# A change to a kernel

A Trainium2 kernel in Tile for eight cores. Each change is traced through the code before it is run; then its result is given, and at the end why.

## The inputs

From the reference program:

~~~python
kernel_name = 'mk_seq_preln_d1_jaxref_r8_8495e8'
~~~

The reference program's inputs, by name, type and shape, before any split over the cores:

~~~text
L0_attn_x: bfloat16 [4, 1024, 256]
L0_attn_z: bfloat16 [4, 256, 256]
L0_attn_W_bc: bfloat16 [128, 256]
L0_attn_W_dt: bfloat16 [256, 64]
L0_attn_b_dt: bfloat16 [256]
L0_attn_A_log: bfloat16 [256, 32]
L0_attn_D_param: bfloat16 [256]
L0_ffn_conv_w: bfloat16 [256, 2]
L0_ffn_Wq: bfloat16 [256, 128]
L0_ffn_Wk: bfloat16 [256, 128]
L0_ffn_Wv: bfloat16 [256, 256]
L0_ffn_Wg: bfloat16 [256, 256]
L0_ffn_router_w: bfloat16 [16, 16, 2]
L0_ffn_Wout: bfloat16 [256, 256]
~~~

## The kernel

This version passes the check below.

~~~python
import math
from contextlib import ExitStack
import concourse.bass as bass
from concourse import mybir
from concourse.libnrt import (
    PhysicalAddress,
    get_dma_mask_from_physical,
    logical_to_physical_core_id,
)
F32 = mybir.dt.float32
BF = mybir.dt.bfloat16
HF = mybir.dt.float16
OP = mybir.AluOpType
ACT = mybir.ActivationFunctionType
AX = mybir.AxisListType
ENG = mybir.EngineType
GROUPS = [list(range(8))]
EPS = 1e-5
NG = 32
KC = 6
def input_shard_spec():
    return {
        "L0_attn_x": (("core_a", "core_b"), None, None),
        "L0_attn_W_dt": ("hbm", None),
        "L0_attn_b_dt": ("hbm",),
        "L0_attn_A_log": ("hbm", None),
        "L0_attn_D_param": ("hbm",),
    }
def kernel(tc, ins, outs):
    nc = tc.nc
    V, S, G, T = nc.vector, nc.scalar, nc.gpsimd, nc.tensor
    out = outs[0]
    x = ins["L0_attn_x"]
    with ExitStack() as st:
        P = st.enter_context(tc.tile_pool(name="cst", bufs=1))
        PS = st.enter_context(tc.tile_pool(name="ps", bufs=1, space=bass.MemoryType.PSUM))
        early = st.enter_context(ExitStack())
        F = early.enter_context(tc.tile_pool(name="front", bufs=1))
        L = early.enter_context(tc.tile_pool(name="loop", bufs=3))
        psf = st.enter_context(ExitStack())
        PF = psf.enter_context(tc.tile_pool(name="psf", bufs=1, space=bass.MemoryType.PSUM))
        st.enter_context(tc.manual_schedule(engines={ENG.PE, ENG.Activation, ENG.DVE, ENG.Pool, ENG.SP}))
        def bank(i, name, dt=F32):
            return (PS if i < 4 else PF).tile([128, 512 if dt == F32 else 1024], dt, name=name, tag=f"b{i}")
        yrecv = P.tile([128, 8, 128], F32, name="yrecv")
        PIECES = ((0, 2), (2, 3), (3, 4))
        evs = [P.tile([128, 8, 256 * (b - a)], BF, name=f"ev{a}") for a, b in PIECES]
        S.preload_act_table_set("natural_log_exp_and_others")
        xb = P.tile([128, 8, 256], BF, name="xb")
        xr = x[0].rearrange("(c p) d -> p c d", p=128)
        wbc = F.tile([128, 256], BF, name="wbc")
        wdt = F.tile([128, 64], BF, name="wdt")
        alog = F.tile([128, 32], BF, name="alog")
        bdr = F.tile([128, 2, 128], BF, name="bdr")
        nc.sync.dma_start(out=wbc[:], in_=ins["L0_attn_W_bc"][:, :])
        nc.scalar.dma_start(out=wdt[:], in_=ins["L0_attn_W_dt"][:, :])
        for j in range(4):
            (nc.sync if j % 2 == 0 else nc.scalar).dma_start(
                out=xb[:, 2 * j : 2 * j + 2], in_=xr[:, 2 * j : 2 * j + 2]
            )
        nc.scalar.dma_start(
            out=bdr[:, 0], in_=ins["L0_attn_b_dt"][:].unsqueeze(0).broadcast_to([128, 128])
        )
        nc.sync.dma_start(
            out=alog[:], in_=ins["L0_attn_A_log"][:, :]
        )
        nc.sync.dma_start(
            out=bdr[:, 1], in_=ins["L0_attn_D_param"][:].unsqueeze(0).broadcast_to([128, 128])
        )
        idb = F.tile([128, 128], BF, name="idb")
        idf = P.tile([128, 128], F32, name="idf")
        zer = F.tile([128, 512], HF, name="zer")
        G.memset(zer[:], 0.0)
        for t in (idb, idf):
            G.memset(t[:], 0.0)
            G.affine_select(
                out=t[:], in_=t[:], compare_op=OP.not_equal, fill=1.0, base=0,
                pattern=[[-1, 128]], channel_multiplier=1,
            )
        eps = P.tile([128, 1], F32, name="eps")
        G.memset(eps[:], EPS)
        off = (V.partition_id() % 2) * 128
        off_g = (G.partition_id() % 2) * 128
        idh = P.tile([128, 128], HF, name="idh")
        V.tensor_copy(out=idh[:], in_=idb[:])
        ktr = [F.tile([128, 1024], HF, name=f"kt{i}") for i in range(4)]
        for t in ktr:
            G.memset(t[:, 0:1], 0.0)
        wsum = F.tile([128, 1], F32, name="wsum")
        V.tensor_reduce(out=wsum[:], in_=wbc[:], axis=AX.X, op=OP.add)
        V.tensor_scalar(out=wsum[:], in0=wsum[:], scalar1=1.0 / 256, scalar2=None, op0=OP.mult)
        wcf = F.tile([128, 256], F32, name="wcf")
        V.tensor_scalar(out=wcf[:], in0=wbc[:], scalar1=wsum[:], scalar2=None, op0=OP.subtract)
        warm = bank(7, "warm")
        def spin(n):
            for _ in range(n):
                T.matmul(warm[:], zer[:, 0:128], zer[:], start=True, stop=True)
        spin(5)
        pw = bank(6, "pw", BF)
        pc = bank(4, "pc")
        pt = bank(5, "pt")
        T.transpose(pw[0:64, 0:128], wdt[:], idb[:])
        spin(1)
        wdtT = F.tile([64, 128], F32, name="wdtT")
        V.tensor_copy(out=wdtT[:], in_=pw[0:64, 0:128])
        for k in range(2):
            T.transpose(pt[:, 128 * k : 128 * k + 128], wcf[:, 128 * k : 128 * k + 128], idf[:])
        for k in range(2):
            T.matmul(
                pc[:, 128 * k : 128 * k + 128], wcf[0:64, 128 * k : 128 * k + 128], wdtT[:],
                start=True, stop=True,
            )
        wall = F.tile([128, 2, 2, 192], HF, name="wall")
        ptv = pt[:, 0:256].rearrange("p (k n) -> p k n", k=2)[:, :, 64:128]
        pcv = pc[:, 0:256].rearrange("p (k n) -> p k n", k=2)
        S.copy(out=wall[:, 0, :, 128:192], in_=ptv)
        S.copy(out=wall[:, 0, :, 0:128], in_=pcv)
        st6 = F.tile([128, 8, 6], F32, name="st6")
        mv = F.tile([128, 8, 2], F32, name="mv")
        v8 = F.tile([128, 8], F32, name="v8")
        lv = F.tile([128, 8], F32, name="lv")
        rstd = P.tile([128, 8], F32, name="rstd")
        r2 = F.tile([128, 8], F32, name="r2")
        std = F.tile([128, 8], F32, name="std")
        nmean = F.tile([128, 8], F32, name="nmean")
        def stats(cs):
            for c in cs:
                V.bn_stats(out=st6[:, c], in_=xb[:, c])
                if c:
                    V.bn_aggr(out=mv[:, c - 1], in_=st6[:, c - 1])
        stats((0, 1, 2, 3, 4))
        V.tensor_tensor(out=wall[:, 1, :, 0:128], in0=pcv, in1=wall[:, 0, :, 0:128], op=OP.subtract)
        V.tensor_tensor(out=wall[:, 1, :, 128:192], in0=ptv, in1=wall[:, 0, :, 128:192], op=OP.subtract)
        stats((5, 6, 7))
        V.bn_aggr(out=mv[:, 7], in_=st6[:, 7])
        V.tensor_scalar(out=v8[:], in0=mv[:, :, 1], scalar1=EPS, scalar2=None, op0=OP.add)
        V.tensor_scalar(out=nmean[:], in0=mv[:, :, 0], scalar1=-1.0, scalar2=None, op0=OP.mult)
        xT = F.tile([128, 2, 1024], BF, name="xT")
        for j in range(4):
            pk = PS.tile([128, 2, 512], BF, name=f"pk{j}", tag=f"b{j}")
            for c in (2 * j, 2 * j + 1):
                for k in range(2):
                    T.transpose(
                        pk[:, k, 128 * (c % 2) : 128 * (c % 2) + 128], xb[:, c, 128 * k : 128 * k + 128], idb[:]
                    )
            S.copy(out=xT[:, :, 256 * j : 256 * j + 256], in_=pk[:, :, 0:256])
            if j == 1:
                aneg = P.tile([128, 32], F32, name="aneg")
                S.activation(aneg[:], alog[:], ACT.Exp)
                S.mul(out=aneg[:], in_=aneg[:], mul=-1.0)
        S.activation(lv[:], v8[:], ACT.Ln)
        S.activation(rstd[:], lv[:], ACT.Exp, scale=-0.5)
        S.activation(r2[:], lv[:], ACT.Exp, scale=-1.0)
        S.preload_act_table(ACT.Softplus)
        pd = [bank((4, 5, 6, 7)[i], f"pd{i}") for i in range(4)]
        def pdv(c):
            return pd[c // 2][:, 128 * (c % 2) : 128 * (c % 2) + 128]
        def by_position(o, c, lo, hi):
            n = 0
            for a in range(2):
                for k in range(2):
                    T.matmul(
                        o, xT[:, k, 128 * c : 128 * c + 128], wall[:, a, k, lo:hi],
                        start=(n == 0), stop=(n == 3), skip_group_check=True,
                    )
                    n += 1
        for c in range(8):
            by_position(pdv(c), c, 0, 128)
        bct = F.tile([128, 8, 64], F32, name="bct")
        pbc = bank(0, "pbc")
        for c in range(8):
            by_position(pbc[:, 64 * c : 64 * c + 64], c, 128, 192)
        dtT = F.tile([128, 1024], F32, name="dtT")
        zd = F.tile([128, 8, 128], F32, name="zd")
        d32 = F.tile([128, 8, 128], F32, name="d32")
        xcr = F.tile([128, 8, 128], F32, name="xcr")
        duh = F.tile([128, 8, 128], HF, name="duh")
        cth = F.tile([128, 8, 32], HF, name="cth")
        ctT = F.tile([32, 1024], HF, name="ctT")
        dBs, dCs = {}, {}
        def diag(ds, g, col, n, name):
            ds[g] = L.tile([128, n, 128], HF, name=name)
            G.affine_select(
                out=ds[g][:], in_=bct[:, 0:n, col : col + 1].broadcast_to([128, n, 128]), compare_op=OP.is_equal,
                fill=0.0, base=0, pattern=[[0, n], [-1, 128]], channel_multiplier=1,
            )
        def diag_b(g):
            diag(dBs, g, g, 8, "dB")
        def diag_c(g):
            diag(dCs, g, 32 + g, KC, "dC")
        def centre(eng, off, c):
            eng.tensor_scalar(
                out=xcr[:, c], in0=xb[:, c, bass.ds(off, 128)], scalar1=nmean[:, c : c + 1],
                scalar2=r2[:, c : c + 1], op0=OP.add, op1=OP.mult,
            )
        ptd = [bank(2 + h, f"ptd{h}") for h in range(2)]
        for h in range(2):
            for c in range(4 * h, 4 * h + 4):
                V.scalar_tensor_tensor(
                    out=zd[:, c], in0=pdv(c), scalar=rstd[:, c : c + 1], in1=bdr[:, 0],
                    op0=OP.mult, op1=OP.add,
                )
            S.activation(d32[:, 4 * h : 4 * h + 4], zd[:, 4 * h : 4 * h + 4], ACT.Softplus)
            if h == 0:
                S.copy(out=bct[:], in_=pbc[:].rearrange("p (c n) -> p c n", c=8))
            for c in range(4):
                T.transpose(ptd[h][:, 128 * c : 128 * c + 128], d32[:, 4 * h + c], idf[:])
        S.preload_act_table(ACT.Exp)
        for c in range(6):
            centre(G, off_g, c)
        diag_b(0)
        diag_b(1)
        for c in range(6, 8):
            centre(V, off, c)
        V.tensor_copy(out=cth[:], in_=bct[:, :, 32:64])
        pct = bank(1, "pct", HF)
        for c in range(8):
            T.transpose(pct[0:32, 128 * c : 128 * c + 128], cth[:, c], idh[:])
        for h in range(2):
            cs = slice(4 * h, 4 * h + 4)
            V.tensor_tensor(out=duh[:, cs], in0=d32[:, cs], in1=xcr[:, cs], op=OP.mult)
        V.tensor_copy(out=ctT[:], in_=pct[0:32, :])
        psf.close()
        psw = st.enter_context(ExitStack())
        PW = psw.enter_context(
            tc.tile_pool(name="psw", bufs=2, space=bass.MemoryType.PSUM, reuse_waits="tile")
        )
        cbs, ats, wps, zs, kTs = {}, {}, {}, {}, {}
        def load_c(g):
            a = 128 * KC if g < NG - 1 else 0
            cbs[g] = L.tile([128, 1024 - a], HF, name="cb" if a else "cl", bufs=4 if a else 1)
            nc.sync.dma_start(
                out=cbs[g][:], in_=ctT[g : g + 1, a:1024].unsqueeze(1).broadcast_to([1, 128, 1024 - a])
            )
        def decay(g):
            ats[g] = L.tile([128, 1024], HF, name="at")
            S.activation(ats[g][:], dtT[:], ACT.Exp, scale=aneg[:, g : g + 1])
        def inject(g):
            wps[g] = PW.tile([128, 1024], F32, name="wp")
            for c in range(8):
                T.matmul(
                    wps[g][:, 128 * c : 128 * c + 128], duh[:, c], dBs[g][:, c], start=True, stop=True,
                    skip_group_check=True,
                )
        def scan(g):
            V.tensor_tensor_scan(
                out=ktr[g % 4][:, 1:1024], data0=wps[g][:, 0:1023], data1=ats[g][:, 1:1024], initial=0.0,
                op0=OP.add, op1=OP.mult,
            )
        def scan_half(g, h):
            k, a, b = ktr[g % 4], 512 * h, 512 * h + 512
            V.tensor_tensor_scan(
                out=k[:, max(a, 1) : b], data0=wps[g][:, max(a, 1) - 1 : b - 1], data1=ats[g][:, max(a, 1) : b],
                initial=k[:, a - 1 : a] if h else 0.0, op0=OP.add, op1=OP.mult,
            )
        def turn(g):
            pk = bank(2 + g % 2, f"kT{g}", HF)
            k = ktr[g % 4]
            for c in range(KC):
                T.transpose(pk[:, 128 * c : 128 * c + 128], k[:, 128 * c : 128 * c + 128], idh[:])
            kTs[g] = L.tile([128, KC, 128], HF, name="kTs")
            S.copy(out=kTs[g][:].rearrange("p c d -> p (c d)"), in_=pk[:, 0 : 128 * KC])
        def sums_turned(g):
            for c in range(KC):
                T.matmul(
                    yp[c // 4][:, 128 * (c % 4) : 128 * (c % 4) + 128], dCs[g][:, c], kTs[g][:, c],
                    start=False, stop=False, skip_group_check=True,
                )
        def read(g):
            a = 128 * KC
            zs[g] = L.tile([128, 1024], HF, name="z")
            (V if g % 2 == 0 else G).tensor_tensor(
                out=zs[g][:, a:1024], in0=ktr[g % 4][:, a:1024], in1=cbs[g][:], op=OP.mult
            )
        def sums(g, cs):
            for c in cs:
                T.matmul(
                    yp[c // 4][:, 128 * (c % 4) : 128 * (c % 4) + 128], zs[g][:, 128 * c : 128 * c + 128], idh[:],
                    start=False, stop=(g == NG - 1), skip_group_check=True,
                )
        load_c(0)
        load_c(1)
        load_c(2)
        inject(0)
        ats[0] = L.tile([128, 1024], HF, name="at")
        for h in range(2):
            S.activation(ats[0][:, 512 * h : 512 * h + 512], ptd[h][:], ACT.Exp, scale=aneg[:, 0:1])
        for h in range(2):
            S.copy(out=dtT[:, 512 * h : 512 * h + 512], in_=ptd[h][:])
        scan(0)
        decay(1)
        off_s = (S.partition_id() % 2) * 128
        inject(1)
        yp = [bank(r, f"yp{r}") for r in range(2)]
        for r in range(2):
            T.matmul(yp[r][:], zer[:, 0:128], zer[:], start=True, stop=False, skip_group_check=True)
        xce = F.tile([128, 8, 128], F32, name="xce")
        due = F.tile([128, 8, 128], F32, name="due")
        xst = F.tile([128, 8, 128], F32, name="xst")
        gbc = F.tile([128, 8, 32], F32, name="gbc")
        gt_ = F.tile([128, 8], F32, name="gt_")
        def own(step):
            if step == 0:
                pass
            elif step == 1:
                V.tensor_tensor(out=gbc[:], in0=bct[:, :, 0:32], in1=bct[:, :, 32:64], op=OP.mult)
                V.tensor_reduce(out=gt_[:], in_=gbc[:], axis=AX.X, op=OP.add)
                V.tensor_tensor(out=std[:], in0=v8[:], in1=rstd[:], op=OP.mult)
            elif 2 <= step < 6:
                cs = slice(2 * step - 4, 2 * step - 2)
                G.tensor_tensor(out=due[:, cs], in0=d32[:, cs], in1=xcr[:, cs], op=OP.mult)
            elif 6 <= step < 10:
                for c in (2 * step - 12, 2 * step - 11):
                    S.mul(out=due[:, c], in_=due[:, c], mul=gt_[:, c : c + 1])
                    S.mul(out=xce[:, c], in_=xcr[:, c], mul=v8[:, c : c + 1])
            elif 10 <= step < 14:
                cs = slice(2 * step - 20, 2 * step - 18)
                G.tensor_tensor(
                    out=xce[:, cs], in0=xce[:, cs], in1=bdr[:, 1].unsqueeze(1).broadcast_to([128, 2, 128]),
                    op=OP.mult,
                )
                for c in (2 * step - 20, 2 * step - 19):
                    S.mul(out=xst[:, c], in_=xb[:, c, bass.ds(off_s, 128)], mul=std[:, c : c + 1])
            elif 14 <= step < 22:
                c = step - 14
                sl = slice(128 * (c % 4), 128 * (c % 4) + 128)
                for t in (due, xce, xst):
                    T.matmul(yp[c // 4][:, sl], idf[:], t[:, c], start=False, stop=False, skip_group_check=True)
        wk = P.tile([128, 2, 128], BF, name="wk")
        wv = P.tile([128, 2, 256], BF, name="wv")
        wq = P.tile([128, 2, 128], BF, name="wq")
        wg = P.tile([128, 2, 256], BF, name="wg")
        wo = P.tile([128, 2, 256], BF, name="wo")
        rw = P.tile([128, 256, 2], BF, name="rw")
        cwb = P.tile([128, 2, 2], BF, name="cwb")
        cwf = P.tile([128, 2, 2], F32, name="cwf")
        wgp = P.tile([128, 2, 16, 16], BF, name="wgp")
        wkr = P.tile([128, 4, 2, 128], HF, name="wkr")
        wkl = P.tile([128, 4, 2, 128], HF, name="wkl")
        rc = P.tile([128, 3, 64, 4], F32, name="rc")
        rs = P.tile([128, 3, 64, 4], F32, name="rs")
        xr_ = P.tile([128, 3, 32, 2, 4], F32, name="xr_")
        mask = P.tile([128, 4, 4, 16], F32, name="mask")
        def wload(t, key):
            nc.sync.dma_start(out=t[:], in_=ins[key][:, :].rearrange("(k p) n -> p k n", p=128))
        def load_ffn_a():
            wload(wk, "L0_ffn_Wk")
            wload(wv, "L0_ffn_Wv")
            nc.sync.dma_start(
                out=rw[:].rearrange("p d r -> p (d r)"),
                in_=ins["L0_ffn_router_w"][:, :, :].flatten().unsqueeze(0).broadcast_to([128, 512]),
            )
            nc.sync.dma_start(out=cwb[:], in_=ins["L0_ffn_conv_w"][:, :].rearrange("(k p) r -> p k r", p=128))
        def load_ffn_b():
            wload(wq, "L0_ffn_Wq")
            wload(wg, "L0_ffn_Wg")
            wop = ins["L0_ffn_Wout"][:, :].rearrange("(h e) n -> e h n", e=16)
            for k in range(2):
                nc.sync.dma_start(out=wo[:, k], in_=wop[8 * k : 8 * k + 8])
        def prep_steps():
            S.copy(out=cwf[:], in_=cwb[:])
            yield
            S.copy(out=wkr[:, 0], in_=wk[:])
            yield
            for k in range(2):
                S.copy(out=wgp[:, k], in_=wg[:, k].rearrange("p (h e) -> p e h", e=16))
                yield
            wk3 = wk[:].rearrange("p k (h i) -> p (k h) i", i=4)
            for dl in range(3):
                for i in range(4):
                    ang = (dl + 1) / 10000.0 ** (i / 4.0)
                    S.mul(out=rc[:, dl, :, i], in_=wk3[:, :, i], mul=math.cos(ang))
                    yield
                    S.mul(out=rs[:, dl, :, i], in_=wk3[:, :, i], mul=math.sin(ang))
                    yield
        prep = prep_steps()
        for g in range(NG):
            if 3 <= g + 3 < NG:
                load_c(g + 3)
            if 0 < g < NG - 1:
                scan(g)
            if g:
                turn(g - 1)
            if g + 2 < NG:
                decay(g + 2)
            if g:
                read(g - 1)
            if g + 2 < NG:
                diag_b(g + 2)
            if g < NG - 1:
                diag_c(g)
            if 2 <= g + 1 < NG:
                inject(g + 1)
            own(g)
            if g:
                sums_turned(g - 1)
                sums(g - 1, range(KC, 8))
            if g == 2:
                load_ffn_a()
            if g == 4:
                load_ffn_b()
            if g == 11:
                cc = st.enter_context(
                    tc.collective(replica_groups=GROUPS, shared_outs=[yrecv[:]] + [e[:] for e in evs], sems=4)
                )
            if g >= 12:
                for _ in range(2):
                    next(prep, None)
        last = NG - 1
        z = zs[last] = L.tile([128, 1024], HF, name="z")
        def read_last(eng, a, b):
            eng.tensor_tensor(out=z[:, a:b], in0=ktr[last % 4][:, a:b], in1=cbs[last][:, a:b], op=OP.mult)
        scan_half(last, 0)
        read_last(G, 0, 384)
        read_last(V, 384, 512)
        scan_half(last, 1)
        read_last(V, 512, 1024)
        S.preload_act_table_set("natural_log_exp_and_others")
        ysend = P.tile([128, 8, 128], F32, name="ysend")
        for h in range(2):
            sums(last, range(4 * h, 4 * h + 4))
            for c in range(4 * h, 4 * h + 4):
                o_, i_ = ysend[:, c], yp[h][:, 128 * (c % 4) : 128 * (c % 4) + 128]
                if c in (4, 5, 6):
                    V.tensor_scalar(out=o_, in0=i_, scalar1=rstd[:, c : c + 1], scalar2=None, op0=OP.mult)
                else:
                    S.mul(out=o_, in_=i_, mul=rstd[:, c : c + 1])
        inc = cc.remote_dma_broadcast_einops(
            yrecv[:], ysend[:], remote_sem=cc.sems[0], rearrange="R P S F -> S P R F"
        )
        cc.wait_inc(cc.sems[0], inc, acquire=[yrecv[:]])
        x1 = yrecv[:].rearrange("p (l f) d -> p l (f d)", l=4)
        early.close()
        psw.close()
        PF = st.enter_context(tc.tile_pool(name="psz", bufs=1, space=bass.MemoryType.PSUM, reuse_waits="tile"))
        Q = st.enter_context(tc.tile_pool(name="tail", bufs=1, reuse_waits="tile"))
        kb = [bank(4 + l, f"kb{l}") for l in range(4)]
        def spin2(n, o=None):
            for _ in range(n):
                T.matmul((o or kb[3])[:], idh[:], wv[:].rearrange("p k n -> p (k n)"), start=True, stop=True)
        spin2(24)
        for _ in prep:
            pass
        def rotate(dl):
            c4 = rc[:, dl].rearrange("p (h r) i -> p h r i", r=2)
            s4 = rs[:, dl].rearrange("p (h r) i -> p h r i", r=2)
            G.tensor_tensor(out=xr_[:, dl, :, 0], in0=c4[:, :, 0], in1=s4[:, :, 1], op=OP.add)
            G.tensor_tensor(out=xr_[:, dl, :, 1], in0=c4[:, :, 1], in1=s4[:, :, 0], op=OP.subtract)
            xf = xr_[:, dl].rearrange("p h r i -> p (h r i)")
            hf = wkr[:, dl + 1].rearrange("p k n -> p (k n)")
            S.copy(out=hf, in_=xf)
            G.tensor_tensor(out=wkl[:, dl + 1].rearrange("p k n -> p (k n)"), in0=xf, in1=hf, op=OP.subtract)
        rotate(0)
        rotate(1)
        rd = Q.tile([128, 256], F32, name="rd")
        V.tensor_tensor(out=rd[:], in0=rw[:, :, 0], in1=rw[:, :, 1], op=OP.subtract)
        wvr = Q.tile([128, 2, 256], F32, name="wvr")
        V.tensor_tensor(out=wvr[:], in0=wv[:], in1=rd[:].unsqueeze(1).broadcast_to([128, 2, 256]), op=OP.mult)
        wdf = Q.tile([128, 2, 16], F32, name="wdf")
        wvm = Q.tile([128, 32], F32, name="wvm")
        wv3 = wv[:].rearrange("p k (h e) -> p (k h) e", e=16)
        V.tensor_reduce(out=wvm[:], in_=wv3, axis=AX.X, op=OP.add)
        V.tensor_reduce(
            out=wdf[:].rearrange("p k h -> p (k h)"),
            in_=wvr[:].rearrange("p k (h e) -> p (k h) e", e=16), axis=AX.X, op=OP.add,
        )
        V.tensor_scalar(out=wvm[:], in0=wvm[:], scalar1=1.0 / 16, scalar2=None, op0=OP.mult)
        wd = Q.tile([128, 2, 16], HF, name="wd")
        V.tensor_copy(out=wd[:], in_=wdf[:])
        wvc = Q.tile([128, 2, 16, 16], HF, name="wvc")
        for k in range(2):
            V.tensor_tensor(
                out=wvc[:, k].rearrange("p e h -> p h e"), in0=wv3[:, 16 * k : 16 * k + 16],
                in1=wvm[:, 16 * k : 16 * k + 16].unsqueeze(2).broadcast_to([128, 16, 16]), op=OP.subtract,
            )
        s26 = Q.tile([128, 4, 6], F32, name="s26")
        mv2 = Q.tile([128, 4, 2], F32, name="mv2")
        rs2 = Q.tile([128, 4], F32, name="rs2")
        for l in range(4):
            V.bn_stats(out=s26[:, l], in_=x1[:, l])
            if l:
                V.bn_aggr(out=mv2[:, l - 1], in_=s26[:, l - 1])
        V.bn_aggr(out=mv2[:, 3], in_=s26[:, 3])
        lv2 = Q.tile([128, 4], F32, name="lv2")
        S.activation(lv2[:], mv2[:, :, 1], ACT.Ln, bias=eps[:])
        S.activation(rs2[:], lv2[:], ACT.Exp, scale=-0.5)
        xn = Q.tile([128, 4, 256], F32, name="xn")
        for l in range(4):
            V.tensor_scalar(
                out=xn[:, l], in0=x1[:, l], scalar1=mv2[:, l, 0:1], scalar2=rs2[:, l : l + 1],
                op0=OP.subtract, op1=OP.mult,
            )
        S.preload_act_table(ACT.Silu)
        G.memset(mask[:], 0.0)
        for l in range(4):
            G.memset(mask[:, l, 0 : l + 1], 1.0)
        m0 = Q.tile([128, 2, 384], F32, name="m0")
        xcv = Q.tile([128, 2, 512], F32, name="xcv")
        xs = Q.tile([128, 2, 512], F32, name="xs")
        xsT = Q.tile([128, 2, 2, 512], HF, name="xsT")
        px = [bank(k, f"px{k}") for k in range(2)]
        for l in range(4):
            for k in range(2):
                T.transpose(
                    px[k][:, 128 * l : 128 * l + 128], xn[:, l, 128 * k : 128 * k + 128], idf[:]
                )
        spin2(12)
        S.mul(out=m0[:, 0], in_=px[0][:, 0:384], mul=cwf[:, 0, 0:1])
        S.mul(out=xcv[:, 0, 0:128], in_=px[0][:, 0:128], mul=cwf[:, 0, 1:2])
        for o_, i_, tap in ((m0[:, 1], px[1][:, 0:384], 0), (xcv[:, 1, 0:128], px[1][:, 0:128], 1)):
            V.tensor_scalar(out=o_, in0=i_, scalar1=cwf[:, 1, tap : tap + 1], scalar2=None, op0=OP.mult)
        for k in range(2):
            V.scalar_tensor_tensor(
                out=xcv[:, k, 128:512], in0=px[k][:, 128:512], scalar=cwf[:, k, 1:2], in1=m0[:, k],
                op0=OP.mult, op1=OP.add,
            )
        for k in range(2):
            S.activation(xsT[:, 0, k], xcv[:, k], ACT.Silu)
        for k in range(2):
            S.activation(xs[:, k], xcv[:, k], ACT.Silu)
            V.tensor_tensor(out=xsT[:, 1, k], in0=xs[:, k], in1=xsT[:, 0, k], op=OP.subtract)
        rotate(2)
        def proj(o, l, *terms, first=True, last=True):
            n, end = 0, 2 * len(terms) - 1
            for a, w_ in terms:
                for k in range(2):
                    T.matmul(
                        o, xsT[:, a, k, 128 * l : 128 * l + 128], w_(k), start=(first and n == 0),
                        stop=(last and n == end), skip_group_check=True,
                    )
                    n += 1
        def keys(l, m, part):
            dl = l - m
            hi = lambda k: wkr[:, dl, k]
            terms = [[(0, hi)], [(1, hi)]]
            if dl:
                terms[0].append((0, lambda k: wkl[:, dl, k]))
            proj(kb[l][:, 128 * m : 128 * m + 128], m, *terms[part], first=part == 0 and m == 0, last=part == 1)
        pdl = bank(3, "pdl")[:, 0:64]
        pq = bank(2, "pq")
        pv = [bank(i, f"pv{i}") for i in range(2)]
        for l in range(4):
            proj(pdl[:, 16 * l : 16 * l + 16], l, (0, lambda k: wd[:, k]))
        for l in range(4):
            proj(
                pv[l // 2][:, 256 * (l % 2) : 256 * (l % 2) + 256], l,
                (0, lambda k: wvc[:, k].rearrange("p e h -> p (e h)")),
            )
        for part in range(2):
            for l in range(4):
                proj(
                    pq[:, 128 * l : 128 * l + 128], l, (part, lambda k: wq[:, k]), first=part == l == 0,
                    last=part == 1,
                )
            for l in range(2):
                for m in range(l + 1):
                    keys(l, m, part)
        for l in range(2, 4):
            for m in range(l + 1):
                for part in range(2):
                    keys(l, m, part)
        q = Q.tile([128, 4, 128], F32, name="q")
        th = Q.tile([128, 64], F32, name="th")
        vv = Q.tile([128, 4, 256], HF, name="vv")
        sg = Q.tile([128, 4, 256], HF, name="sg")
        S.activation(th[:], pdl, ACT.Abs)
        S.activation(th[:], th[:], ACT.Tanh, scale=0.5)
        S.activation(q[:].rearrange("p l d -> p (l d)"), pq[:], ACT.Silu)
        for i in range(2):
            S.copy(out=vv[:, 2 * i : 2 * i + 2].rearrange("p l d -> p (l d)"), in_=pv[i][:])
        rt = Q.tile([128, 4, 16], F32, name="rt")
        eq = Q.tile([128, 4, 4, 16], F32, name="eq")
        cnt = Q.tile([128, 4, 16], F32, name="cnt")
        inv = Q.tile([128, 4, 16], F32, name="inv")
        ws = Q.tile([128, 4, 16], F32, name="ws")
        ew = Q.tile([128, 4, 4, 16], F32, name="ew")
        V.tensor_scalar(out=rt[:].rearrange("p l h -> p (l h)"), in0=pdl, scalar1=0.0, scalar2=None, op0=OP.is_ge)
        V.tensor_tensor(
            out=eq[:], in0=rt[:].unsqueeze(1).broadcast_to([128, 4, 4, 16]),
            in1=rt[:].unsqueeze(2).broadcast_to([128, 4, 4, 16]), op=OP.is_equal,
        )
        G.tensor_tensor(out=eq[:], in0=eq[:], in1=mask[:], op=OP.mult)
        G.tensor_tensor(out=cnt[:], in0=eq[:, :, 0], in1=eq[:, :, 1], op=OP.add)
        G.tensor_tensor(out=inv[:], in0=eq[:, :, 2], in1=eq[:, :, 3], op=OP.add)
        G.tensor_tensor(out=cnt[:], in0=cnt[:], in1=inv[:], op=OP.add)
        prod = Q.tile([128, 4, 4, 128], F32, name="prod")
        qk = Q.tile([128, 4, 4, 16], F32, name="qk")
        wgt = Q.tile([128, 4, 4, 16], HF, name="wgt")
        wvt = Q.tile([128, 10, 16, 16], HF, name="wvt")
        sq = Q.tile([128, 4, 256], F32, name="sq")
        var = Q.tile([128, 4, 16], F32, name="var")
        rso = Q.tile([128, 4, 16], HF, name="rso")
        grs = Q.tile([128, 4, 16, 16], HF, name="grs")
        gt = Q.tile([128, 4, 256], HF, name="gt")
        gT = Q.tile([128, 4, 2, 128], HF, name="gT")
        fin = Q.tile([128, 1024], BF, name="fin")
        po = {}
        def scores(l):
            n = l + 1
            V.tensor_tensor(
                out=prod[:, l, 0:n], in0=kb[l][:, 0 : 128 * n].rearrange("p (m d) -> p m d", d=128),
                in1=q[:, l : l + 1].broadcast_to([128, n, 128]), op=OP.mult,
            )
            V.tensor_reduce(
                out=qk[:, l, 0:n].rearrange("p m h -> p (m h)"),
                in_=prod[:, l, 0:n].rearrange("p m (h e) -> p (m h) e", e=8), axis=AX.X, op=OP.add,
            )
        def mix(l):
            n = l + 1
            b0 = l * (l + 1) // 2
            V.scalar_tensor_tensor(
                out=wgt[:, l, 0:n], in0=qk[:, l, 0:n], scalar=0.5 * 8.0 ** -0.5, in1=ew[:, l, 0:n],
                op0=OP.mult, op1=OP.mult,
            )
            V.tensor_tensor(
                out=wvt[:, b0 : b0 + n],
                in0=vv[:, 0:n].rearrange("p m (e h) -> p m e h", h=16),
                in1=wgt[:, l, 0:n].unsqueeze(2).broadcast_to([128, n, 16, 16]), op=OP.mult,
            )
            po[l] = bank((0, 1, 4, 5)[l], f"po{l}")[:, 0:256]
            for m in range(n):
                T.matmul(
                    po[l], idh[:], wvt[:, b0 + m].rearrange("p e h -> p (e h)"), start=(m == 0), stop=(m == l),
                    skip_group_check=True,
                )
        def square(l):
            S.activation(sq[:, l], po[l], ACT.Square, scale=0.25)
        def variance(l):
            V.tensor_reduce(
                out=var[:, l], in_=sq[:, l].rearrange("p (e h) -> p h e", h=16), axis=AX.X, op=OP.add
            )
        lv3 = Q.tile([128, 4, 16], F32, name="lv3")
        def norm(a, b):
            sl = slice(a, b)
            S.activation(lv3[:, sl], var[:, sl], ACT.Ln, bias=eps[:])
            S.activation(rso[:, sl], lv3[:, sl], ACT.Exp, scale=-0.5)
        def gate(l):
            V.tensor_tensor(
                out=grs[:, l], in0=sg[:, l].rearrange("p (e h) -> p e h", h=16),
                in1=rso[:, l].unsqueeze(1).broadcast_to([128, 16, 16]), op=OP.mult,
            )
            V.tensor_tensor(
                out=gt[:, l], in0=po[l], in1=grs[:, l].rearrange("p e h -> p (e h)"), op=OP.mult,
            )
        def send(i):
            a, b = PIECES[i]
            for arm in tc.SwitchCoreId([ENG.Pool, ENG.SP]):
                me = arm.logical % 8
                cores = [logical_to_physical_core_id(arm.logical - me + r, arm.node_id_4) for r in range(8)]
                to = PhysicalAddress.from_phys(cores[0], node_id=arm.node_id_4)
                masks = [get_dma_mask_from_physical(c, cores[0]) for c in cores]
                if me:
                    cc.remote_dma(
                        evs[i][:, me], fin[:, 256 * a : 256 * b], remote_sem=cc.sems[1 + i], pid=to.pnc,
                        routing_id=to.rid, dma_engine_mask=masks[me],
                    )
                else:
                    for l in range(a, b):
                        nc.sync.dma_start(out=out[l, 0:128], in_=fin[:, 256 * l : 256 * l + 256])
                    cc.wait_inc(
                        cc.sems[1 + i], sum(m.bit_count() for m in masks[1:]), acquire=[evs[i][:]]
                    )
                    for l in range(a, b):
                        nc.sync.dma_start(
                            out=out[l, 128:1024].rearrange("(c p) d -> p c d", p=128),
                            in_=evs[i][:, 1:8, 256 * (l - a) : 256 * (l - a) + 256],
                        )
        pg = [bank(2 + i, f"pg{i}") for i in range(2)]
        for l in range(4):
            proj(
                pg[l // 2][:, 256 * (l % 2) : 256 * (l % 2) + 256], l,
                (0, lambda k: wgp[:, k].rearrange("p e h -> p (e h)")),
            )
        for i in range(2):
            S.activation(sg[:, 2 * i : 2 * i + 2].rearrange("p l d -> p (l d)"), pg[i][:], ACT.Silu)
        scores(0)
        V.reciprocal(out=inv[:], in_=cnt[:])
        V.scalar_tensor_tensor(
            out=ws[:], in0=th[:].rearrange("p (l h) -> p l h", l=4), scalar=1.0, in1=inv[:], op0=OP.add, op1=OP.mult
        )
        G.tensor_tensor(
            out=ew[:], in0=eq[:], in1=ws[:].unsqueeze(2).broadcast_to([128, 4, 4, 16]), op=OP.mult
        )
        scores(1)
        def flip(l0, n, b1):
            pgt = bank(b1, f"pgt{l0}", HF)
            for l in range(l0, l0 + n):
                for k in range(2):
                    c0 = 256 * (l - l0) + 128 * k
                    T.transpose(pgt[:, c0 : c0 + 128], gt[:, l, 128 * k : 128 * k + 128], idh[:])
            S.copy(out=gT[:, l0 : l0 + n].rearrange("p l k t -> p (l k t)"), in_=pgt[:, 0 : 256 * n])
        def project(l0, n, b2):
            pf = bank(b2, f"pf{l0}")
            for l in range(l0, l0 + n):
                for k in range(2):
                    T.matmul(
                        pf[:, 256 * (l - l0) : 256 * (l - l0) + 256], gT[:, l, k], wo[:, k], start=(k == 0),
                        stop=(k == 1), skip_group_check=True,
                    )
            return pf
        def add(l0, n, pf):
            V.tensor_tensor(
                out=fin[:, 256 * l0 : 256 * (l0 + n)], in0=pf[:, 0 : 256 * n],
                in1=x1[:, l0 : l0 + n].rearrange("p l d -> p (l d)"), op=OP.add,
            )
        warm2 = bank(3, "warm2")
        scores(2)
        mix(0)
        square(0)
        mix(1)
        square(1)
        spin2(7, warm2)
        S.preload_act_table_set("natural_log_exp_and_others")
        scores(3)
        variance(0)
        variance(1)
        norm(0, 2)
        mix(2)
        square(2)
        gate(0)
        gate(1)
        flip(0, 2, 6)
        pf = project(0, 2, 7)
        mix(3)
        variance(2)
        norm(2, 3)
        square(3)
        add(0, 2, pf)
        send(0)
        gate(2)
        variance(3)
        norm(3, 4)
        flip(2, 1, 2)
        gate(3)
        flip(3, 1, 3)
        pf2 = project(2, 1, 0)
        pf3 = project(3, 1, 1)
        add(2, 1, pf2)
        send(1)
        add(3, 1, pf3)
        send(2)
~~~

## The check

Each version is built for the chip and then run in the instruction-level simulator with its race detector on. The run must end, and the outputs must be finite and agree with the reference within bounds. A version can fail by a data race, a semaphore race, a deadlock, NaN or inf, wrong values, a read of memory that it has not written, or a refusal by the build. The simulator fills memory that was never written with NaN and refuses most reads of bytes that still belong to an earlier tile. Tile gives a tile its slot at its first write; tiles of one tag take their slots in the order in which the code first writes them, while other ready work may be reordered; a deadlock over slots is found when the kernel is built.

## Change 1, to the kernel above

~~~diff
--- before.py
+++ after.py
@@ -476,15 +476,16 @@
         s26 = Q.tile([128, 4, 6], F32, name="s26")
         mv2 = Q.tile([128, 4, 2], F32, name="mv2")
         rs2 = Q.tile([128, 4], F32, name="rs2")
-        for l in range(4):
-            V.bn_stats(out=s26[:, l], in_=x1[:, l])
-            if l:
-                V.bn_aggr(out=mv2[:, l - 1], in_=s26[:, l - 1])
-        V.bn_aggr(out=mv2[:, 3], in_=s26[:, 3])
         lv2 = Q.tile([128, 4], F32, name="lv2")
-        S.activation(lv2[:], mv2[:, :, 1], ACT.Ln, bias=eps[:])
-        S.activation(rs2[:], lv2[:], ACT.Exp, scale=-0.5)
         xn = Q.tile([128, 4, 256], F32, name="xn")
+        for h in range(2):
+            sl = slice(2 * h, 2 * h + 2)
+            for l in (2 * h, 2 * h + 1):
+                V.bn_stats(out=s26[:, l], in_=x1[:, l])
+            for l in (2 * h, 2 * h + 1):
+                V.bn_aggr(out=mv2[:, l], in_=s26[:, l])
+            S.activation(lv2[:, sl], mv2[:, sl, 1], ACT.Ln, bias=eps[:])
+            S.activation(rs2[:, sl], lv2[:, sl], ACT.Exp, scale=-0.5)
         for l in range(4):
             V.tensor_scalar(
                 out=xn[:, l], in0=x1[:, l], scalar1=mv2[:, l, 0:1], scalar2=rs2[:, l : l + 1],
@@ -518,7 +519,6 @@
             S.activation(xsT[:, 0, k], xcv[:, k], ACT.Silu)
         for k in range(2):
             S.activation(xs[:, k], xcv[:, k], ACT.Silu)
-            V.tensor_tensor(out=xsT[:, 1, k], in0=xs[:, k], in1=xsT[:, 0, k], op=OP.subtract)
         rotate(2)
         def proj(o, l, *terms, first=True, last=True):
             n, end = 0, 2 * len(terms) - 1
@@ -541,11 +541,6 @@
         pv = [bank(i, f"pv{i}") for i in range(2)]
         for l in range(4):
             proj(pdl[:, 16 * l : 16 * l + 16], l, (0, lambda k: wd[:, k]))
-        for l in range(4):
-            proj(
-                pv[l // 2][:, 256 * (l % 2) : 256 * (l % 2) + 256], l,
-                (0, lambda k: wvc[:, k].rearrange("p e h -> p (e h)")),
-            )
         for part in range(2):
             for l in range(4):
                 proj(
@@ -555,19 +550,27 @@
             for l in range(2):
                 for m in range(l + 1):
                     keys(l, m, part)
-        for l in range(2, 4):
-            for m in range(l + 1):
-                for part in range(2):
-                    keys(l, m, part)
+        for l in range(4):
+            proj(
+                pv[l // 2][:, 256 * (l % 2) : 256 * (l % 2) + 256], l,
+                (0, lambda k: wvc[:, k].rearrange("p e h -> p (e h)")),
+            )
+        pg = [bank(2 + i, f"pg{i}") for i in range(2)]
+        for l in (2, None, 3):
+            if l is None:
+                for g in range(4):
+                    proj(
+                        pg[g // 2][:, 256 * (g % 2) : 256 * (g % 2) + 256], g,
+                        (0, lambda k: wgp[:, k].rearrange("p e h -> p (e h)")),
+                    )
+            else:
+                for m in range(l + 1):
+                    for part in range(2):
+                        keys(l, m, part)
         q = Q.tile([128, 4, 128], F32, name="q")
         th = Q.tile([128, 64], F32, name="th")
         vv = Q.tile([128, 4, 256], HF, name="vv")
         sg = Q.tile([128, 4, 256], HF, name="sg")
-        S.activation(th[:], pdl, ACT.Abs)
-        S.activation(th[:], th[:], ACT.Tanh, scale=0.5)
-        S.activation(q[:].rearrange("p l d -> p (l d)"), pq[:], ACT.Silu)
-        for i in range(2):
-            S.copy(out=vv[:, 2 * i : 2 * i + 2].rearrange("p l d -> p (l d)"), in_=pv[i][:])
         rt = Q.tile([128, 4, 16], F32, name="rt")
         eq = Q.tile([128, 4, 4, 16], F32, name="eq")
         cnt = Q.tile([128, 4, 16], F32, name="cnt")
@@ -575,7 +578,11 @@
         ws = Q.tile([128, 4, 16], F32, name="ws")
         ew = Q.tile([128, 4, 4, 16], F32, name="ew")
         V.tensor_scalar(out=rt[:].rearrange("p l h -> p (l h)"), in0=pdl, scalar1=0.0, scalar2=None, op0=OP.is_ge)
-        V.tensor_tensor(
+        S.activation(th[:], pdl, ACT.Abs)
+        S.activation(th[:], th[:], ACT.Tanh, scale=0.5)
+        for k in range(2):
+            V.tensor_tensor(out=xsT[:, 1, k], in0=xs[:, k], in1=xsT[:, 0, k], op=OP.subtract)
+        G.tensor_tensor(
             out=eq[:], in0=rt[:].unsqueeze(1).broadcast_to([128, 4, 4, 16]),
             in1=rt[:].unsqueeze(2).broadcast_to([128, 4, 4, 16]), op=OP.is_equal,
         )
@@ -583,12 +590,24 @@
         G.tensor_tensor(out=cnt[:], in0=eq[:, :, 0], in1=eq[:, :, 1], op=OP.add)
         G.tensor_tensor(out=inv[:], in0=eq[:, :, 2], in1=eq[:, :, 3], op=OP.add)
         G.tensor_tensor(out=cnt[:], in0=cnt[:], in1=inv[:], op=OP.add)
+        V.reciprocal(out=inv[:], in_=cnt[:])
+        V.scalar_tensor_tensor(
+            out=ws[:], in0=th[:].rearrange("p (l h) -> p l h", l=4), scalar=1.0, in1=inv[:], op0=OP.add, op1=OP.mult
+        )
+        G.tensor_tensor(
+            out=ew[:], in0=eq[:], in1=ws[:].unsqueeze(2).broadcast_to([128, 4, 4, 16]), op=OP.mult
+        )
+        S.activation(q[:].rearrange("p l d -> p (l d)"), pq[:], ACT.Silu)
+        for i in range(2):
+            S.copy(out=vv[:, 2 * i : 2 * i + 2].rearrange("p l d -> p (l d)"), in_=pv[i][:])
+        for i in range(2):
+            S.activation(sg[:, 2 * i : 2 * i + 2].rearrange("p l d -> p (l d)"), pg[i][:], ACT.Silu)
+        S.preload_act_table_set("natural_log_exp_and_others")
         prod = Q.tile([128, 4, 4, 128], F32, name="prod")
         qk = Q.tile([128, 4, 4, 16], F32, name="qk")
         wgt = Q.tile([128, 4, 4, 16], HF, name="wgt")
         wvt = Q.tile([128, 10, 16, 16], HF, name="wvt")
-        sq = Q.tile([128, 4, 256], F32, name="sq")
-        var = Q.tile([128, 4, 16], F32, name="var")
+        sq = Q.tile([128, 4, 256], BF, name="sq")
         rso = Q.tile([128, 4, 16], HF, name="rso")
         grs = Q.tile([128, 4, 16, 16], HF, name="grs")
         gt = Q.tile([128, 4, 256], HF, name="gt")
@@ -625,10 +644,16 @@
                 )
         def square(l):
             S.activation(sq[:, l], po[l], ACT.Square, scale=0.25)
+        idn = Q.tile([128, 128], BF, name="idn")
+        G.tensor_copy(out=idn[:], in_=idh[:])
+        warm2 = bank(3, "warm2")
+        var = bank(2, "var")[:, 0:64].rearrange("p (l h) -> p l h", l=4)
         def variance(l):
-            V.tensor_reduce(
-                out=var[:, l], in_=sq[:, l].rearrange("p (e h) -> p h e", h=16), axis=AX.X, op=OP.add
-            )
+            for e in range(16):
+                T.matmul(
+                    var[:, l], idn[:], sq[:, l, 16 * e : 16 * e + 16], start=(e == 0), stop=(e == 15),
+                    skip_group_check=True,
+                )
         lv3 = Q.tile([128, 4, 16], F32, name="lv3")
         def norm(a, b):
             sl = slice(a, b)
@@ -665,23 +690,6 @@
                             out=out[l, 128:1024].rearrange("(c p) d -> p c d", p=128),
                             in_=evs[i][:, 1:8, 256 * (l - a) : 256 * (l - a) + 256],
                         )
-        pg = [bank(2 + i, f"pg{i}") for i in range(2)]
-        for l in range(4):
-            proj(
-                pg[l // 2][:, 256 * (l % 2) : 256 * (l % 2) + 256], l,
-                (0, lambda k: wgp[:, k].rearrange("p e h -> p (e h)")),
-            )
-        for i in range(2):
-            S.activation(sg[:, 2 * i : 2 * i + 2].rearrange("p l d -> p (l d)"), pg[i][:], ACT.Silu)
-        scores(0)
-        V.reciprocal(out=inv[:], in_=cnt[:])
-        V.scalar_tensor_tensor(
-            out=ws[:], in0=th[:].rearrange("p (l h) -> p l h", l=4), scalar=1.0, in1=inv[:], op0=OP.add, op1=OP.mult
-        )
-        G.tensor_tensor(
-            out=ew[:], in0=eq[:], in1=ws[:].unsqueeze(2).broadcast_to([128, 4, 4, 16]), op=OP.mult
-        )
-        scores(1)
         def flip(l0, n, b1):
             pgt = bank(b1, f"pgt{l0}", HF)
             for l in range(l0, l0 + n):
@@ -703,36 +711,35 @@
                 out=fin[:, 256 * l0 : 256 * (l0 + n)], in0=pf[:, 0 : 256 * n],
                 in1=x1[:, l0 : l0 + n].rearrange("p l d -> p (l d)"), op=OP.add,
             )
-        warm2 = bank(3, "warm2")
+        scores(0)
+        scores(1)
         scores(2)
         mix(0)
         square(0)
+        variance(0)
         mix(1)
         square(1)
-        spin2(7, warm2)
-        S.preload_act_table_set("natural_log_exp_and_others")
+        variance(1)
         scores(3)
-        variance(0)
-        variance(1)
         norm(0, 2)
         mix(2)
         square(2)
+        variance(2)
         gate(0)
         gate(1)
         flip(0, 2, 6)
         pf = project(0, 2, 7)
         mix(3)
-        variance(2)
         norm(2, 3)
         square(3)
+        variance(3)
         add(0, 2, pf)
         send(0)
         gate(2)
-        variance(3)
         norm(3, 4)
-        flip(2, 1, 2)
+        flip(2, 1, 3)
         gate(3)
-        flip(3, 1, 3)
+        flip(3, 1, 6)
         pf2 = project(2, 1, 0)
         pf3 = project(3, 1, 1)
         add(2, 1, pf2)
~~~

### Trace

1. Hunks in order.
- Layer statistics: one pass over l=0..3 becomes two halves. It touches `s26`, `mv2`, `lv2`, `rs2`.
- Conv tail: `V.tensor_tensor(out=xsT[:, 1, k], ...)` leaves the Silu loop.
- `pv` projections (banks 0, 1) move behind the q and key(0, 1) projections.
- `pg` (tags b2, b3) moves ahead of `keys(3, ...)`, and the key loop becomes `(2, None, 3)`.
- The activations of `pdl`, `pq` and `pv` move down.
- The `xsT[:, 1, k]` subtract reappears after `th`, and `eq` moves from V to G.
- `inv`, `ws`, `ew`, `sg` and the table preload move up.
- `sq` becomes BF and the SBUF `var` tile goes. `var` becomes a view of bank 2, filled by matmuls with a new `idn`.
- `scores`, `variance` and `flip` are reordered, `spin2(7, warm2)` is gone, and the flips of l=2, 3 use banks 3 and 6.

2. Statistics. h=0 covers `sl` 0:2: bn_stats 0, 1, then bn_aggr 0, 1, then Ln and Exp on columns 0:2. h=1 covers 2:4. Every column of `rs2` is written before the `xn` loop reads it. This hunk closes.

3. The xsT move. The tile is `[128, 2, 2, 512]`; index 0 of dim 1 is the fp16 value and index 1 the residue. `S.activation(xsT[:, 0, k], xcv[:, k], ACT.Silu)` writes the first half for k=0, 1. The next loop now writes only `xs[:, k]`. Who writes `xsT[:, 1, k]` before its first read? The search runs down the code from there.
- `pdl` projections use `(0, ...)`: half 0 only.
- `for part in range(2)`, part=0, l=0..3: `(part, lambda k: wq[:, k])` uses a=0.
- part=1, l=0: the stationary operand is `xsT[:, 1, 0, 0:128]`, then `xsT[:, 1, 1, 0:128]`. No line has written them.
- `keys(0, 0, 1)` takes `terms[1] = [(1, hi)]`, the same half; so do `keys(1, 0, 1)` and `keys(1, 1, 1)`.
- In the `(2, None, 3)` loop, `keys(2, m, 1)` and `keys(3, m, 1)` read it too, up to column 512.
The only write of that half stands after all of these, below `S.activation(th[:], th[:], ACT.Tanh, scale=0.5)`.

4. Could the later subtract still reach the matmuls first? Dependencies come from the order in which accesses are recorded: a read recorded before the write gets no wait on it, while the write waits for the earlier readers. The kernel names all five engines in `tc.manual_schedule`, and no printed line adds a manual dependency from V to PE. So the subtract follows the last residue read, `keys(3, 3, 1)`, and every part=1 product sees bytes from before it.

5. What is in those bytes? `Q` opens after `early.close()`. Its region may overlap the closed `front` and `loop` pools, whose bytes belong to earlier tiles, or may lie on bytes never written. The half-0 write gives xsT its slot but writes nothing in half 1: with k stride 512 and half stride 1024 elements, half 0 is elements 0..1023 and half 1 is 1024..2047. Either state is an invalid read.

6. Does the early `pg` stop the run before that? `pg[0]` shares tag b2 with `pq`, whose reader `S.activation(q..., pq[:])` is written later; `pg[1]` shares b3 with `pdl`, read by `rt` on V and Abs on S. PE reaches `pg` after the part=1 q products, `keys(0..1)`, `pv` and `keys(2)`. The S chain Abs, Tanh, Silu q needs only `pdl` and `pq`, both complete by then. On V, `rt` stands ahead of the moved subtract, so the subtract's wait for `keys(3)` does not hold `rt`. PE gets both banks, runs `keys(3)`, and then the subtract goes. No cycle appears. In any case the first bad read, part=1 with l=0, precedes `pg` on PE.

7. `pv` banks 0 and 1 follow `px`, whose readers (`m0`, `xcv`) are all written before. Closed by those lines.

8. `eq` on G reads `rt`, `mask` and writes SBUF tiles only, so Pool does not touch PSUM. `V.reciprocal(out=inv[:], in_=cnt[:])` follows the G write of `cnt` and the G read of `inv`. `th` is written before `ws` reads it.

9. `var` in bank 2: `variance(0)` starts a group of 16 matmuls, with `start` at e=0 and `stop` at e=15, one l at a time. Each `start` clears written-bits of the whole bank, as the Trainium skill's PSUM page states, but not data. Groups for l=0..3 run one after another with none left open, so completed columns keep their sums. The operands are both bf16, and each moving slice is 16 columns. The layout `p (e h)` makes slice e hold all 16 heads, so the sum over e matches the old reduce. The bf16 rounding of `sq` is relative 2^-9 per term and small in a variance.

10. The flip for l=2 uses b3, after `pg[1]`; `warm2` is never written. The flip for l=3 uses b6, after `pgt0`, which its S.copy read earlier. `var` stays in b2 to the last `norm(3, 4)`, with no later b2 tile. These close.

11. Forecast: the certain fault is the residue half of `xsT`, read by the part=1 q projection before any line writes it. This holds on every schedule and comes ahead of the other changed places on PE. The first report should be a read of unwritten or foreign bytes; if the read were let through, NaN or stale residues would follow in `pq` and `kb`.

Verdict before the run: it reads memory that it has not written, or goes out of bounds (chance of passing: 3 in 100).

### Result

The version was refused by the build.

~~~text
AssertionError: tensor_tensor on nc.gpsimd: is_equal with in0 dt.float32, in1 dt.float32 and out dt.float32 has no Pool-engine datapath: with a floating-point out the Pool engine runs only pow, or add, subtract and mult on floating-point inputs (neuron-cc: NCC_IBIR766 "the Pool engine only supports pow/add/subtract/mult for float TensorTensor", or NCC_IXCG966 / NCC_IXCG083 when in0 is a 32- or 64-bit integer); use nc.vector.tensor_tensor
~~~

## Trying a fix

The build refuses a `G.tensor_tensor` with `op=OP.is_equal`, two float32 inputs and a float32 output: with a floating-point output, Pool has only pow, add, subtract and mult. Change 1 made it by turning the `V.tensor_tensor(` that writes `eq` into `G.tensor_tensor(`; `rt` and `eq` are F32. Step 8 checked only the memory spaces. The comparison must return to V; the other Pool tensor_tensor calls use add, subtract or mult. The refusal hides the fault of step 3: part 1 of `pq` and of `keys` reads `xsT[:, 1, k]` before its only write. That write must be recorded before the first part=1 product. Placing it after the `pdl` projections, with `rt` in front, keeps the change's V order of `rt` before the subtracts.

~~~diff
--- before.py
+++ after.py
@@ -542,4 +542,8 @@
         for l in range(4):
             proj(pdl[:, 16 * l : 16 * l + 16], l, (0, lambda k: wd[:, k]))
+        rt = Q.tile([128, 4, 16], F32, name="rt")
+        V.tensor_scalar(out=rt[:].rearrange("p l h -> p (l h)"), in0=pdl, scalar1=0.0, scalar2=None, op0=OP.is_ge)
+        for k in range(2):
+            V.tensor_tensor(out=xsT[:, 1, k], in0=xs[:, k], in1=xsT[:, 0, k], op=OP.subtract)
         for part in range(2):
             for l in range(4):
@@ -572,5 +576,4 @@
         vv = Q.tile([128, 4, 256], HF, name="vv")
         sg = Q.tile([128, 4, 256], HF, name="sg")
-        rt = Q.tile([128, 4, 16], F32, name="rt")
         eq = Q.tile([128, 4, 4, 16], F32, name="eq")
         cnt = Q.tile([128, 4, 16], F32, name="cnt")
@@ -578,10 +581,7 @@
         ws = Q.tile([128, 4, 16], F32, name="ws")
         ew = Q.tile([128, 4, 4, 16], F32, name="ew")
-        V.tensor_scalar(out=rt[:].rearrange("p l h -> p (l h)"), in0=pdl, scalar1=0.0, scalar2=None, op0=OP.is_ge)
         S.activation(th[:], pdl, ACT.Abs)
         S.activation(th[:], th[:], ACT.Tanh, scale=0.5)
-        for k in range(2):
-            V.tensor_tensor(out=xsT[:, 1, k], in0=xs[:, k], in1=xsT[:, 0, k], op=OP.subtract)
-        G.tensor_tensor(
+        V.tensor_tensor(
             out=eq[:], in0=rt[:].unsqueeze(1).broadcast_to([128, 4, 4, 16]),
             in1=rt[:].unsqueeze(2).broadcast_to([128, 4, 4, 16]), op=OP.is_equal,
~~~

V has the comparison, and both residue halves are now written before part 1 reads them. The `pdl` products need only half 0, so V waiting for them closes no cycle. The early `pg` waits for the readers of `pq` and `pdl`, which S and V reach without PE going on. No tile is added. What stays open is the never written `warm2`, the handling of `pg` written before `pq` is read, and bf16 `sq` against the bounds. These seem small risks. Chance of passing: 83 in 100.

The patched version passed the check.

The pass shows that the version with both mends meets the check; it was not run on a chip. Moving `eq` back to V cures the refusal for the check and gives up only that move to Pool. The earlier `xsT[:, 1, k]` write makes the part=1 products wait for the subtracts, an order they need. It had only to be recorded before the first part=1 product, so a place inside the loop, ahead of part 1, would also have served. No run tested that hunk alone, so the second fault is unproven by the runs. The check reported no further fault.

## Why change 1 failed

The rule comes from the message: whether Pool can run a `tensor_tensor` depends on its ALU operation together with the dtypes of its inputs and its output, besides the memory that the operands lie in. In the kernel that passed, the same expression was issued as `V.tensor_tensor`, and the engine was what protected it. The instruction is refused while the kernel is built, so neither the race detector nor the simulator begins.

On a chip. The build refuses this version, so no program exists and nothing reaches a chip.

The trace in hindsight. Step 8 went wrong. It closed "`eq` on G" because the operands lie in SBUF, and never asked whether Pool can run `OP.is_equal` on F32 operands. The printed code gave a hint: in the passing kernel every Pool `tensor_tensor` uses add, subtract or mult, and the one with `is_equal` stands on `V`. The `affine_select` comparisons on G are a different instruction. The hint is not the rule, which the message states.

Step 11 then ranked a read in the run as the first report, although a refusal by the build precedes any run.

Step 9 gave too small a figure for the rounding of `sq`: bf16 keeps eight significant bits, so rounding to nearest can be off by up to 2^-8 of a term, not 2^-9. The refusal does not turn on it, and the patched version kept bf16 `sq` and met the bounds.

Steps 3 and 4, which decide the separate fault of `xsT[:, 1, k]`, hold by the printed order. No run reached it, because the refusal came first and the patched version mends both: its subtracts again precede those reads.

To carry over. When a change moves an elementwise instruction from VectorE to Pool, check its ALU operation together with the dtypes of in0, in1 and out, as well as whether its operands lie in SBUF: a float32 `is_equal` in `tensor_tensor` is refused there.
